# A change to a kernel

A Trainium2 kernel in raw Bass. Each change is traced through the code before it is run; then its result is given, and at the end why.

## The inputs

The reference program's inputs, by name, type and shape:

~~~text
x: float32 [2, 96, 96, 96]
L0_conv_in_proj_w: float32 [384, 96]
L0_conv_off1_w: float32 [192, 192, 3, 3]
L0_conv_off1_b: float32 [192]
L0_conv_bn_gamma: float32 [192]
L0_conv_bn_beta: float32 [192]
L0_conv_bn_mean: float32 [192]
L0_conv_bn_var: float32 [192]
L0_conv_off2_w: float32 [2, 192, 1, 1]
L0_conv_x_proj_weight: float32 [4, 38, 192]
L0_conv_dt_projs_weight: float32 [4, 192, 6]
L0_conv_dt_projs_bias: float32 [4, 192]
L0_conv_A_logs: float32 [768, 16]
L0_conv_Ds: float32 [768]
L0_conv_ln_gamma: float32 [192]
L0_conv_ln_beta: float32 [192]
L0_conv_out_proj_w: float32 [96, 192]
L1_conv_norm_g: float32 [96]
L1_conv_norm_b: float32 [96]
L1_conv_gate_w1: float32 [24, 96]
L1_conv_gate_b1: float32 [24]
L1_conv_gate_w2: float32 [4, 24]
L1_conv_gate_b2: float32 [4]
L1_conv_in_proj_w: float32 [384, 96]
L1_conv_conv_w: float32 [192, 1, 4]
L1_conv_conv_b: float32 [192]
L1_conv_x_proj_w: float32 [38, 192]
L1_conv_dt_proj_w: float32 [192, 6]
L1_conv_dt_proj_b: float32 [192]
L1_conv_A_log: float32 [192, 16]
L1_conv_D: float32 [192]
L1_conv_out_proj_w: float32 [96, 192]
L2_conv_in_proj_w: float32 [384, 96]
L2_conv_conv_w: float32 [192, 1, 3, 3]
L2_conv_conv_b: float32 [192]
L2_conv_x_proj_w: float32 [4, 38, 192]
L2_conv_dt_w: float32 [4, 192, 6]
L2_conv_dt_b: float32 [4, 192]
L2_conv_A_logs: float32 [768, 16]
L2_conv_Ds: float32 [768]
L2_conv_gn_gamma: float32 [192]
L2_conv_gn_beta: float32 [192]
L2_conv_out_proj_w: float32 [96, 192]
L3_conv_in_proj_w: float32 [96, 384]
L3_conv_conv_w: float32 [192, 1, 3, 3]
L3_conv_conv_b: float32 [192]
L3_conv_x_proj_weight: float32 [4, 192, 38]
L3_conv_dt_proj_weight: float32 [4, 192, 6]
L3_conv_dt_proj_bias: float32 [4, 192]
L3_conv_A_log: float32 [192, 16]
L3_conv_D_skip: float32 [192]
L3_conv_ln_gamma: float32 [192]
L3_conv_ln_beta: float32 [192]
L3_conv_out_proj_w: float32 [192, 96]
~~~

## The kernel

This version passes the check below. Parts that the changes do not touch are left out, as marked.

~~~python
from contextlib import ExitStack
import numpy as np
import concourse.bass as bass
from concourse import mybir
F32 = mybir.dt.float32
BF16 = mybir.dt.bfloat16
U16 = mybir.dt.uint16
ALU = mybir.AluOpType
ACT = mybir.ActivationFunctionType
P = 128
IMAGES = 2
CH = 96
HID = 192
TILES = 3
STATES = 16
# ... lines 16 to 19 left out
L = SIDE * SIDE
# ... lines 21 to 26 left out
BC_ROWS = 2 * IMAGES * STATES
DBL_ROWS = BC_ROWS + IMAGES * RANK
PARTS = 3
ONE = 1
RESET_DELTA = 1.0e30
class Phase:
# ... lines 33 to 41 left out
    def sb(self, name, shape, dt=F32):
        return self.stack.enter_context(self.nc.sbuf_tensor(f"{self.name}_{name}", shape, dt))
    def ps(self, name, shape, dt=F32):
        return self.stack.enter_context(self.nc.psum_tensor(f"{self.name}_{name}", shape, dt))
    def sem(self, name):
        self.sems.append(self.stack.enter_context(self.nc.semaphore(f"{self.name}_{name}")))
        self.fresh.append(self.sems[-1])
        return self.sems[-1]
# ... lines 50 to 64 left out
SUB = CHUNK // 3
# ... lines 66 to 98 left out
        x, scale, bias, loaded, stats = group_norm_head(nc, ph, x_d, w)
# ... lines 100 to 107 left out
        eye = ph.sb("eye", [P, P])
# ... lines 109 to 231 left out
    scale = ph.sb("scale", [CH, IMAGES])
# ... lines 233 to 235 left out
    loaded = ph.sem("x_loaded")
# ... lines 237 to 286 left out
def project(nc, l, x_d, w, xs_d, z_d, normed):
    with Phase(nc, f"proj{l}") as ph:
# ... lines 289 to 311 left out
        with ph.block() as block:
# ... lines 313 to 332 left out
            def _(a):
                if normed:
                    a.wait_ge(loaded, 32 + ONE)
                with a.Fori(0, STEPS // 2) as i:
                    for j in range(2):
                        a.wait_ge(z_psum, i * 2 + j + ONE)
                        for b in range(IMAGES):
# ... lines 340 to 342 left out
                            else:
                                last = nc.scalar.activation(xn[:, j, b, :], src, ACT.Identity, bias=bias[:, b:b + 1],
                                                            scale=scale[:, b:b + 1])
# ... lines 346 to 371 left out
def conv_depthwise(nc, l, w, xs_d, u_d):
    with Phase(nc, f"conv{l}") as ph:
# ... lines 374 to 381 left out
        loaded = ph.sem("loaded")
# ... lines 383 to 386 left out
        with ph.block() as block:
# ... lines 388 to 404 left out
            def _(t):
                t.wait_ge(loaded, 16 * (2 + TILES) + ONE)
                t.wait_ge(edges, 2 + ONE)
                with t.Fori(0, STEPS // 2) as i:
                    for j in range(2):
                        t.wait_ge(u_stored[j], i * 16 + ONE)
                        for m in range(TILES):
                            for tap in range(TAPS):
                                dy, dx = divmod(tap, 3)
                                last = nc.tensor.matmul(psum[j][:, m, 0:N], taps[:, tap, m // 2, :],
                                                        grid[:, m, bass.ds(i * (2 * ROWS) + (j * ROWS + dy), ROWS), dx:dx + SIDE],
                                                        start=(tap == 0), stop=(tap == TAPS - 1))
                        last.then_inc(conv_done, 1)
            @block.scalar
            def _(a):
                a.wait_ge(loaded, 16 * (2 + TILES) + ONE)
                with a.Fori(0, STEPS // 2) as i:
                    for j in range(2):
                        a.wait_ge(conv_done, i * 2 + (j + 1) + ONE)
                        for m in range(TILES):
                            last = nc.scalar.activation(u_o[:, j, m, :], psum[j][:, m, 0:N], ACT.Silu, bias=bias[:, m:m + 1])
                        last.then_inc(u_ready, 1)
def conv_sampled(nc, w, xs_d, u_d):
    with Phase(nc, "conv0") as ph:
# ... lines 429 to 434 left out
        scale = ph.sb("scale", [P, TILES])
# ... lines 436 to 449 left out
        loaded = ph.sem("loaded")
# ... lines 451 to 457 left out
        spread = ph.sem("spread")
# ... lines 459 to 463 left out
        with ph.block() as block:
            @block.sync
            def _(sp):
# ... lines 467 to 470 left out
                with sp.Fori(0, STEPS // 2) as i:
# ... lines 472 to 477 left out
            def _(g):
                g.memset(grid[:, :, 0, :], 0.0).then_inc(edges, 1)
                g.memset(grid[:, :, PADDED - 1, :], 0.0).then_inc(edges, 1)
                with g.Fori(0, STEPS // 2) as i:
                    for j in range(2):
                        g.wait_ge(tanh_done, i * 2 + (j + 1) + ONE)
                        g.wait_ge(spread, i * 6 + 3 * j + ONE)
                        g.sem_inc(passed, 1)
                        g.tensor_scalar(frac[:, 1, :], frac[:, 0, :], 0.5, 0.5, ALU.mult, ALU.add).then_inc(frac_ready, 1)
            @block.tensor
            def _(t):
                t.wait_ge(loaded, 16 * 7 + ONE)
                t.wait_ge(edges, 2 + ONE)
                with t.Fori(0, STEPS // 2) as i:
                    for j in range(2):
                        t.wait_ge(gelu_done, i * 6 + 3 * j + ONE)
                        for m in range(TILES):
                            n = 0
                            for tap in range(TAPS):
                                dy, dx = divmod(tap, 3)
                                for src, blk in FEEDS[m]:
                                    last = nc.tensor.matmul(p_conv[:, m, 0:N], taps[:, tap, blk, :],
# ... lines 500 to 502 left out
                        last.then_inc(conv_done, 1)
                        t.wait_ge(gelu_done, i * 6 + (3 * j + 3) + ONE)
                        for m in range(TILES):
                            last = nc.tensor.matmul(p_off[:, 0:N], off_w[:, m, :], gel[:, m, :], start=(m == 0), stop=(m == 2))
                        last.then_inc(off_done, 1)
                        t.wait_ge(frac_ready, i * 2 + (j + 1) + ONE)
                        for m in range(TILES):
                            v = 3 * j + m
                            t.wait_ge(lerp, i * (6 * STEP) + max(v - 1, 0) * STEP + ONE)
                            for axis in range(2):
                                last = nc.tensor.matmul(p_frac[v % 2][:, axis, 0:N], off_sel[:, axis, m, :], frac[:, 1, :],
                                                        start=True, stop=True)
                            last.then_inc(spread, 1)
            @block.scalar
            def _(a):
# ... lines 518 to 521 left out
                with a.Fori(0, STEPS // 2) as i:
                    for j in range(2):
                        a.wait_ge(conv_done, i * 2 + (j + 1) + ONE)
                        a.wait_ge(off_done, i * 2 + j + ONE)
                        for m in range(TILES):
                            nc.scalar.activation(gel[:, m, :], p_conv[:, m, 0:N], ACT.Gelu, bias=shift[:, m:m + 1],
                                                 scale=scale[:, m:m + 1]).then_inc(gelu_done, 1)
# ... lines 529 to 532 left out
            def _(d):
                nc.vector.memset(eps[:], 1e-5).then_inc(consts, 1)
                d.wait_ge(consts, 2 + ONE)
                nc.vector.reciprocal(scale[:], tmp[:]).then_inc(consts, 1)
                d.wait_ge(consts, 3 + ONE)
                nc.vector.tensor_tensor(scale[:], scale[:], bn[:, 1, :], ALU.mult).then_inc(consts, 1)
                nc.vector.tensor_tensor(shift[:], bn[:, 0, :], bn[:, 3, :], ALU.subtract).then_inc(consts, 1)
                d.wait_ge(consts, 5 + ONE)
                nc.vector.tensor_tensor(tmp[:], shift[:], scale[:], ALU.mult).then_inc(consts, 1)
                d.wait_ge(consts, 6 + ONE)
                nc.vector.tensor_tensor(shift[:], tmp[:], bn[:, 2, :], ALU.add).then_inc(consts, 1)
                d.wait_ge(loaded, 16 * 7 + ONE)
                d.wait_ge(edges, 2 + ONE)
                with d.Fori(0, STEPS // 2) as i:
                    for j in range(2):
                        for m in range(TILES):
# ... lines 549 to 558 left out
                            d.wait_ge(spread, i * 6 + (v + 1) + ONE)
                            d.wait_ge(lerp, s + 1 + ONE)
                            nc.vector.tensor_tensor(top[:], diff[:, 0:ROWS, :], fx, ALU.mult).then_inc(lerp, 1)
                            nc.vector.tensor_tensor(bot[:], diff[:, 1:ROWS + 1, :], fx, ALU.mult).then_inc(lerp, 1)
                            d.wait_ge(lerp, s + 2 + ONE)
                            nc.vector.tensor_tensor(top[:], top[:], here, ALU.add).then_inc(lerp, 1)
                            d.wait_ge(lerp, s + 3 + ONE)
                            nc.vector.tensor_tensor(bot[:], bot[:], below, ALU.add).then_inc(lerp, 1)
# ... lines 567 to 569 left out
                            nc.vector.tensor_tensor(bot[:], bot[:], fy, ALU.mult).then_inc(lerp, 1)
                            d.wait_ge(lerp, s + 7 + ONE)
                            d.wait_ge(u_stored[j], i * 16 + ONE)
                            nc.vector.tensor_tensor(u_o[:, j, m, :].rearrange("p (r c) -> p r c", c=SIDE), bot[:], top[:],
                                                    ALU.add).then_inc(lerp, 1)
def prepare(nc, l, w, map_d, map_cols, delta_d, du_d, bc_d, useq_d):
    with Phase(nc, f"prep{l}") as ph:
        causal = l == 1
        DW = CHUNK
# ... lines 579 to 596 left out
        delta = ph.sb("delta", [P, 2, DW])
        du = ph.sb("du", [P, 2, DW])
# ... lines 599 to 602 left out
        loaded = ph.sem("loaded")
# ... lines 604 to 631 left out
        with ph.block() as block:
            @block.sync
            def _(sp):
# ... lines 635 to 642 left out
                with sp.Fori(0, DIRS * CHUNKS // 2) as i:
                    for j in range(2):
# ... lines 645 to 648 left out
                        for part, (buf, ready) in enumerate(((hi, hi_ready), (mid, mid_ready), (lo, lo_ready))):
                            sp.wait_ge(ready, i * 2 + (j + 1) + ONE)
                            sp.sem_inc(sp_passed, 1)
                            rows = IMAGES * STATES
# ... lines 653 to 655 left out
                        for m in range(TILES):
# ... lines 657 to 659 left out
                            sp.dma_start(du_d[:, m, bass.ds(at, DW)], du[:, v % 2, :]).then_inc(du_stored[v % 2], 16)
                            if l == 0:
                                sp.wait_ge(reset_done, i * 6 + (v + 1) + ONE)
                            sp.dma_start(delta_d[:, m, bass.ds(at, DW)], delta[:, v % 2, :]).then_inc(delta_stored[v % 2], 16)
# ... lines 664 to 670 left out
            def _(g):
                g.wait_ge(loaded, 16 * n_loads + ONE)
                for k in range(DIRS):
# ... lines 674 to 676 left out
                    with g.Fori(0, CHUNKS // 2) as i:
# ... lines 678 to 698 left out
            def _(t):
                t.wait_ge(loaded, 16 * n_loads + ONE)
                for k in range(DIRS):
                    with t.Fori(0, CHUNKS // 2) as i:
                        for j in range(2):
                            it = i * 2 + (k * CHUNKS + j)
                            if causal:
                                t.wait_ge(raw_ready, it * TILES + TILES + ONE)
                                t.wait_ge(halo_ready, it * 2 + (k + 2) + ONE)
                                for m in range(TILES):
                                    for n in range(3):
                                        q = m * 3 + n
                                        t.wait_ge(useq_ready, it * 9 + max(q - 1, 0) + ONE)
                                        for tap in range(SEQ_TAPS):
                                            last = nc.tensor.matmul(p_conv[:, (q + j) % 2, 0:SUB], taps[:, tap, m // 2, :],
                                                                    raw[:, m, n * SUB + tap:n * SUB + tap + SUB],
                                                                    start=(tap == 0), stop=(tap == SEQ_TAPS - 1))
                                        last.then_inc(conv_done, 1)
# ... lines 717 to 721 left out
                            for n in range(3):
                                for m in range(TILES):
                                    last = nc.tensor.matmul(p_dbl[:, n, 0:SUB], wx[:, k, m, :], useq[:, j, m, n * SUB:(n + 1) * SUB],
                                                            start=(m == 0), stop=(m == 2))
                            last.then_inc(dbl_done, 1)
                            t.wait_ge(dtv_ready, it + 1 + ONE)
                            for m in range(TILES):
                                t.wait_ge(delta_ready, it * 3 + m + ONE)
                                for n in range(3):
                                    last = nc.tensor.matmul(p_dt[:, n, 0:SUB], wdt[BC_ROWS:DBL_ROWS, k, m, :],
                                                            dtv[BC_ROWS:DBL_ROWS, n * SUB:(n + 1) * SUB], start=True, stop=True)
                                last.then_inc(dt_done, 1)
            @block.scalar
            def _(a):
                a.wait_ge(loaded, 16 * n_loads + ONE)
                for k in range(DIRS):
                    with a.Fori(0, CHUNKS // 2) as i:
                        for j in range(2):
# ... lines 740 to 750 left out
                            nc.scalar.activation(dtv[BC_ROWS:DBL_ROWS, :].rearrange("p (n s) -> p n s", n=3),
                                                 p_dbl[BC_ROWS:DBL_ROWS, :, 0:SUB], ACT.Copy).then_inc(dtv_ready, 1)
                            a.wait_ge(bc_stored, it * 96 + ONE)
                            a.wait_ge(lo_ready, it + ONE)
                            nc.scalar.activation(hi[:].rearrange("p (n s) -> p n s", n=3), p_dbl[0:BC_ROWS, :, 0:SUB],
                                                 ACT.Copy).then_inc(hi_ready, 1)
                            a.wait_ge(rest_ready, it + 1 + ONE)
                            nc.scalar.activation(mid[:], rest[:], ACT.Copy).then_inc(mid_ready, 1)
                            for m in range(TILES):
                                v = 3 * j + m
                                a.wait_ge(capped, it * 3 + (m + 1) + ONE)
                                nc.scalar.activation(sp_b[:, v % 2, :], sp_b[:, v % 2, :], ACT.Exp).then_inc(exp_done, 1)
# ... lines 763 to 765 left out
            def _(d):
                d.sem_inc(du_ready, DU_FREE)
                d.wait_ge(loaded, 16 * n_loads + ONE)
                for k in range(DIRS):
                    with d.Fori(0, CHUNKS // 2) as i:
                        for j in range(2):
# ... lines 772 to 777 left out
                            nc.vector.tensor_tensor(lo[:], rest[:], mid[:], ALU.subtract).then_inc(lo_ready, 1)
                            for m in range(TILES):
                                v = 3 * j + m
                                x3 = p_dt[:, :, 0:SUB]
                                b = dtb[:, k, m:m + 1]
                                d.wait_ge(dt_done, it * 3 + (m + 1) + ONE)
                                d.wait_ge(delta_ready, it * 3 + m + ONE)
                                nc.vector.tensor_scalar(sp_b[:, v % 2, :].rearrange("p (n s) -> p n s", n=3), x3, b, 40.0,
                                                        ALU.add, ALU.min).then_inc(capped, 1)
                                d.wait_ge(log_done, it * 3 + (m + 1) + ONE)
                                uses = i * 48 + (k * (CHUNKS // 2) * 48 + 16 * (v // 2))
                                d.wait_ge(delta_stored[v % 2], uses + ONE)
                                d.wait_ge(du_stored[v % 2], uses + ONE)
                                nc.vector.scalar_tensor_tensor(out=delta[:, v % 2, :].rearrange("p (n s) -> p n s", n=3), in0=x3,
                                                               scalar=b, in1=sp_b[:, v % 2, :].rearrange("p (n s) -> p n s", n=3),
                                                               op0=ALU.add, op1=ALU.max).then_inc(delta_ready, 1)
                                d.wait_ge(delta_ready, it * 3 + (m + 1) + ONE)
                                nc.vector.tensor_tensor(du[:, v % 2, :], delta[:, v % 2, :], useq[:, j, m, :],
                                                        ALU.mult).then_inc(du_ready, 1)
                                if l == 0:
                                    d.wait_ge(du_ready, it * 3 + (DU_FREE + m + 1) + ONE)
                                    nc.vector.memset(delta[:, v % 2, :].rearrange("p (w n) -> p w n", n=WINDOW)[:, :, 0:1],
                                                     RESET_DELTA).then_inc(reset_done, 1)
STEP_T = 1024
SCAN_CHUNKS = L // STEP_T
UNROLL = 3
# ... lines 804 to 813 stand in the diff
        H = T // 2
        a_all = ph.sb("a_all", [P, DIRS, UNITS])
        a_cur = ph.sb("a_cur", [P, UNITS])
        sel = ph.sb("sel", [PARTS * IMAGES * STATES, UNITS, P], BF16)
        eye = ph.sb("eye", [P, P])
        delta = ph.sb("delta", [P, UNROLL, TILES, T])
        du = ph.sb("du", [P, UNROLL, TILES, T])
        bc = ph.sb("bc", [PARTS * IMAGES * STATES, UNROLL, 2, T], BF16)
        da = ph.sb("da", [P, DA_SLOTS, T])
# ... lines 823 to 828 stand in the diff
        p_y = ph.ps("p_y", [P, T])
        consts = ph.sem("consts")
        a_ready = ph.sem("a_ready")
# ... lines 832 to 841 stand in the diff
        y_ready = ph.sem("y_ready")
        y_stored = ph.sem("y_stored")
# ... lines 844 to 857 stand in the diff
                sp.dma_start(a_all[:], w["alog"]).then_inc(consts, 16)
                sp.dma_start(sel[:].bitcast(U16), w["sel"]).then_inc(consts, 16)
                sp.dma_start(eye[:], w["eye"]).then_inc(consts, 16)
                def load(at, s):
                    sp.dma_start(delta[:, s], delta_d[:, :, bass.ds(at, T)]).then_inc(loaded[s], 16)
                    sp.dma_start(du[:, s], du_d[:, :, bass.ds(at, T)]).then_inc(loaded[s], 16)
                    sp.dma_start(bc[:, s], bc_d[:, :, bass.ds(at, T)].rearrange("t r n -> r t n")).then_inc(loaded[s], 16)
                def store(g, at):
                    sp.wait_ge(y_ready, g * TILES + TILES + ONE)
                    sp.dma_start(y_d[:, :, bass.ds(at, T)], y[:]).then_inc(y_stored, 16)
                for s in range(UNROLL):
                    load(s * T, s)
# ... lines 870 to 876 stand in the diff
                sp.wait_ge(y_stored, 16 * ALL + ONE)
            @block.gpsimd
            def _(g):
                with g.Fori(0, DIRS) as k:
                    g.wait_ge(scanned, k * (SCAN_CHUNKS * UNITS) + ONE)
                    g.wait_ge(state_ready, k * ((SCAN_CHUNKS + 1) * UNITS) + ONE)
                    g.sem_inc(passed, 1)
# ... lines 884 to 894 stand in the diff
                nc.scalar.activation(a_all[:], a_all[:], ACT.Exp).then_inc(a_ready, 1)
                with a.Fori(0, DIRS) as k:
                    a.wait_ge(a_ready, k + 1 + ONE)
                    a.wait_ge(da_ready, k * (SCAN_CHUNKS * UNITS) + ONE)
                    nc.scalar.activation(a_cur[:], a_all[:, bass.ds(k, 1), :].rearrange("p k u -> p (k u)"), ACT.Copy,
# ... lines 900 to 991 stand in the diff
        DW = CHUNK
        acc = ph.sb("acc", [P, 2, L])
        dskip = ph.sb("dskip", [P, TILES, DIRS])
        dsum = ph.sb("dsum", [P, TILES])
        y = ph.sb("y", [P, 2, DW])
        if gated:
            us = ph.sb("us", [P, 2, DW])
            gate = ph.sb("gate", [IMAGES * DIRS, L])
            gsel = ph.sb("gsel", [IMAGES * DIRS, DIRS, TILES, P])
            p_gate = [ph.ps(f"p_gate{j}", [P, 3, 512]) for j in range(2)]
        BN = 512
        NBN = L // BN
        if stat_d is not None:
            bn = ph.sb("bn", [P, NBN, 6])
            mv = ph.sb("mv", [P, TILES, 2])
        consts = ph.sem("consts")
        u_loaded = [ph.sem(f"u_loaded{m}") for m in range(TILES)]
        y_loaded = [ph.sem(f"y_loaded{j}") for j in range(2)]
        skip = ph.sem("skip")
        gated_y = ph.sem("gated_y")
        spread = ph.sem("spread")
        added = ph.sem("added")
        stats = ph.sem("stats")
        stored = [ph.sem(f"stored{m}") for m in range(TILES)]
        stat_stored = ph.sem("stat_stored")
# ... lines 1017 to 1020 left out
        with ph.block() as block:
            @block.sync
            def _(sp):
# ... lines 1024 to 1027 left out
                for m in range(TILES):
# ... lines 1029 to 1032 left out
                    with sp.Fori(0, PER // 2) as i:
# ... lines 1034 to 1048 left out
            if gated:
                @block.tensor
                def _(t):
                    t.wait_ge(consts, 48 + ONE)
                    for m in range(TILES):
                        for k in range(DIRS):
                            with t.Fori(0, CHUNKS // 2) as i:
                                for j in range(2):
# ... lines 1057 to 1059 left out
                                    for n in range(3):
# ... lines 1061 to 1071 left out
                                        last = nc.tensor.matmul(p_gate[j][:, n, 0:SUB], gsel[:, k, m, :], blk, start=True, stop=True)
                                    last.then_inc(spread, 1)
            @block.vector
            def _(d):
                d.sem_inc(added, 2 * PAIRS)
                d.wait_ge(consts, (48 if gated else 16) + ONE)
                nc.vector.tensor_reduce(dsum[:], dskip[:], mybir.AxisListType.X, ALU.add).then_inc(skip, 1)
                d.wait_ge(skip, 1 + ONE)
                for m in range(TILES):
# ... lines 1081 to 1085 left out
                    else:
                        d.wait_ge(u_loaded[m], 16 + ONE)
                        nc.vector.tensor_scalar(acc[:, m % 2, :], acc[:, m % 2, :], dsum[:, m:m + 1], None, ALU.mult).then_inc(skip, 1)
                    d.wait_ge(skip, m + 2 + ONE)
                    for k in range(DIRS):
                        with d.Fori(0, CHUNKS // 2) as i:
                            for j in range(2):
                                it = i * 2 + ((m * DIRS + k) * CHUNKS + j)
                                d.wait_ge(y_loaded[j], i * Y_LOADS + ((m * DIRS + k) * (CHUNKS // 2) + 1) * Y_LOADS + ONE)
                                if gated:
                                    nc.vector.scalar_tensor_tensor(out=y[:, j, :], in0=us[:, j, :], scalar=dskip[:, m, k:k + 1],
                                                                   in1=y[:, j, :], op0=ALU.mult, op1=ALU.add).then_inc(gated_y, 1)
                                    d.wait_ge(gated_y, it * 2 + 1 + ONE)
                                    d.wait_ge(spread, it + 1 + ONE)
# ... lines 1100 to 1103 left out
                                    nc.vector.tensor_tensor(y3, y3, g3, ALU.mult).then_inc(gated_y, 1)
                                    d.wait_ge(gated_y, it * 2 + 2 + ONE)
                                d.wait_ge(added, it * PAIRS + 2 * PAIRS + ONE)
                                for dst, src in walk_pairs(walks[k], i * 2 + j, grid, y[:, j, :]):
                                    nc.vector.tensor_tensor(dst, dst, src, ALU.add).then_inc(added, 1)
# ... lines 1109 to 1117 left out
def finish(nc, l, w, x_d, ym_d, z_d, stat_d, out_d):
    with Phase(nc, f"fin{l}") as ph:
# ... lines 1120 to 1143 left out
        loaded = [ph.sem(f"loaded{j}") for j in range(2)]
# ... lines 1145 to 1158 left out
        LOADS = 48
        with ph.block() as block:
            @block.sync
            def _(sp):
# ... lines 1163 to 1175 left out
                with sp.Fori(0, STEPS // 2 - 1) as i:
# ... lines 1177 to 1184 left out
            def _(t):
                t.wait_ge(consts, 16 * N_CONST + ONE)
                if stat_d is not None:
                    t.wait_ge(head, 3 + ONE)
                    for m in range(TILES):
                        for n, (src, blk) in enumerate(FEED_AVG[m]):
                            last = nc.tensor.matmul(p_a[:, m, 0:2], avg[:, blk, :], mv[:, src, :], start=(n == 0),
                                                    stop=(n == len(FEED_AVG[m]) - 1))
                    last.then_inc(head, 1)
                with t.Fori(0, STEPS // 2) as i:
                    for j in range(2):
                        it = i * 2 + j
                        if layer_norm:
                            t.wait_ge(loaded[j], i * LOADS + LOADS + ONE)
                            t.wait_ge(centred, it + ONE)
                            for m in range(TILES):
                                for n, (src, blk) in enumerate(FEED_AVG[m]):
                                    last = nc.tensor.matmul(p_a[:, m, 0:N], avg[:, blk, :], ym[:, j, src, :], start=(n == 0),
                                                            stop=(n == len(FEED_AVG[m]) - 1))
                            last.then_inc(mean_done, 1)
                            t.wait_ge(squared, it + 1 + ONE)
                            t.wait_ge(dev_done, it + ONE)
                            for m in range(TILES):
                                for n, (src, blk) in enumerate(FEED_AVG[m]):
                                    last = nc.tensor.matmul(p_b[:, m, 0:N], avg[:, blk, :], sq[:, src, :], start=(n == 0),
                                                            stop=(n == len(FEED_AVG[m]) - 1))
                            last.then_inc(var_done, 1)
                        t.wait_ge(gated, it + 1 + ONE)
                        t.wait_ge(out_ready, it + ONE)
                        for b in range(IMAGES):
                            nc.tensor.matmul(p_o[:, b, 0:N], wo[:, 0, :], t_[:, b, :], start=True, stop=False)
                            last = nc.tensor.matmul(p_o[:, b, 0:N], wo[:, 1 + b, :], t_[:, 2, :], start=False, stop=True)
                        last.then_inc(projected, 1)
            @block.scalar
            def _(a):
# ... lines 1220 to 1225 left out
                with a.Fori(0, STEPS // 2) as i:
                    for j in range(2):
                        it = i * 2 + j
                        if layer_norm:
# ... lines 1230 to 1236 left out
                            for m in range(TILES):
                                last = nc.scalar.activation(yc[:, m, :], yc[:, m, :], ACT.Identity, bias=gb[:, 1, m:m + 1],
                                                            scale=gb[:, 0, m:m + 1])
                                last.then_inc(affine, 1)
                        elif stat_d is not None:
                            a.wait_ge(loaded[j], i * LOADS + LOADS + ONE)
                            a.wait_ge(gated, it + ONE)
                            for m in range(TILES):
                                nc.scalar.activation(yc[:, m, :], ym[:, j, m, :], ACT.Identity, bias=sft[:, m:m + 1],
                                                     scale=scl[:, m:m + 1]).then_inc(affine, 1)
            @block.vector
            def _(d):
                nc.vector.memset(eps[:], 1e-6 if l == 2 else 1e-5).then_inc(head, 1)
                if stat_d is not None:
                    d.wait_ge(consts, 16 * N_CONST + ONE)
                    nc.vector.tensor_tensor(s1[:], mv[:, :, 0], mv[:, :, 0], ALU.mult).then_inc(head, 1)
                    d.wait_ge(head, 2 + ONE)
                    nc.vector.tensor_tensor(mv[:, :, 1], mv[:, :, 1], s1[:], ALU.add).then_inc(head, 1)
# ... lines 1255 to 1257 left out
                    nc.vector.tensor_tensor(s1[:], gmv[:, :, 0], gmv[:, :, 0], ALU.mult).then_inc(head, 1)
# ... lines 1259 to 1263 left out
                    nc.vector.tensor_tensor(scl[:], scl[:], gb[:, 0, :], ALU.mult).then_inc(head, 1)
                    d.wait_ge(head, 10 + ONE)
                    nc.vector.tensor_tensor(s1[:], scl[:], gmv[:, :, 0], ALU.mult).then_inc(head, 1)
                    d.wait_ge(head, 11 + ONE)
                    nc.vector.tensor_tensor(sft[:], gb[:, 1, :], s1[:], ALU.subtract).then_inc(head, 1)
                with d.Fori(0, STEPS // 2) as i:
                    for j in range(2):
                        it = i * 2 + j
                        d.wait_ge(loaded[j], i * LOADS + LOADS + ONE)
                        src = yc
                        if layer_norm:
# ... lines 1275 to 1280 left out
                            nc.vector.tensor_tensor(yc[:], yc[:], sq[:], ALU.mult).then_inc(normed, 1)
                            d.wait_ge(affine, i * 6 + (3 * j + 3) + ONE)
                            y_in = yc[:]
                        elif stat_d is not None:
# ... lines 1285 to 1289 left out
                        nc.vector.tensor_tensor(t_[:], y_in, z[:, j], ALU.mult).then_inc(gated, 1)
                        d.wait_ge(projected, it + 1 + ONE)
                        d.wait_ge(stored[j], i * 16 + ONE)
                        nc.vector.tensor_tensor(o[:, j], x[:, j], p_o[:, :, 0:N], ALU.add).then_inc(out_ready, 1)
def program(nc, w, x_in, x_out, layers):
    def dram(name, shape, dt=F32):
        return nc.dram_tensor(name, shape, dt, kind="Internal").ap()
# ... lines 1297 to 1301 left out
    bc_d = dram("bc_d", [2, PARTS * IMAGES * STATES, DIRS * L], BF16)
# ... lines 1303 to 1310 left out
    for n, l in enumerate(layers):
# ... lines 1312 to 1320 left out
        elif l != 1:
# ... lines 1322 to 1354 left out
def in_proj_layout(m):
    out = np.zeros((CH, 2, 3, P), np.float32)
    for half in range(2):
        part = m[:, half * HID:(half + 1) * HID]
        out[:, half, 0] = part[:, LO]
        out[:, half, 1, :HH] = part[:, HI]
        out[:, half, 2, HH:] = part[:, HI]
    return out
def x_proj_layout(m):
    out = np.zeros((P, DIRS, TILES, DBL_ROWS), np.float32)
    for k in range(DIRS):
        dt, b, c = m[k, :RANK].T, m[k, RANK:RANK + STATES].T, m[k, RANK + STATES:].T
        for img in range(IMAGES):
            rows = slice(0, P), slice(img * HH, (img + 1) * HH)
            for part, width, base in ((b, STATES, 0), (c, STATES, 2 * STATES), (dt, RANK, 4 * STATES)):
# ... lines 1370 to 1373 left out
def dt_layout(m):
    out = np.zeros((IMAGES * RANK, DIRS, TILES, P), np.float32)
    for k in range(DIRS):
        for img in range(IMAGES):
            rows = slice(img * RANK, (img + 1) * RANK)
            out[rows, k, img, :] = m[k, LO].T
# ... lines 1380 to 1387 left out
def constants():
# ... lines 1389 to 1393 left out
    sel = np.zeros((PARTS, IMAGES, STATES, TILES, STATES, P), np.float32)
# ... lines 1395 to 1491 left out
~~~

## The check

Each version is built for the chip and then run in the instruction-level simulator with its race detector on. The run must end, and the outputs must be finite and agree with the reference within bounds. A version can fail by a data race, a semaphore race, a deadlock, NaN or inf, wrong values, a read of memory that it has not written, or a refusal by the build. The simulator fills memory that was never written with NaN and refuses most reads of bytes that still belong to an earlier tile. The race detector takes semaphore waits and drains, with what follows from them, as order. Queue order serves between TensorE's matmuls and transposes, except in the row-tile case below; on another engine it does not order a compute instruction's write after an earlier compute instruction's read, whatever the distance. It also counts as data races, when nothing orders them, two engines on one PSUM bank and 32-partition quadrant, reads included; two matmuls from different row tiles of one tiling mode into one bank and quadrant; and two Pool instructions in which different Q7 cores both read or both write the same 16 partitions, the cores being counted from each operand's start partition. A wait on an engine's compute instruction covers its earlier compute instructions. Most reads of SBUF or PSUM bytes last written under another tensor's name are refused, padding included.

## Change 1, to the kernel above

~~~diff
--- before.py
+++ after.py
@@ -804,10 +804,17 @@
 UNITS = TILES * STATES
 DA_SLOTS = 3
 DBU_SLOTS = 3
-H_SLOTS = 4
-HC_SLOTS = 4
+H_SLOTS = 6
+HC_SLOTS = 6
+C_SLOTS = 2
 BANK_SLOTS = 3
-REDUCE_LAG = 4
+REDUCE_LAG = 5
+EVAC_AT = 5
+ROUND = UNROLL * UNITS
+def on_pool(u):
+    return u % 3 != 2
+def pool_units(u):
+    return (u // 3) * 2 + min(u % 3, 2)
 def scan(nc, l, w, delta_d, du_d, bc_d, y_d):
     with Phase(nc, f"scan{l}") as ph:
         T = STEP_T
@@ -823,6 +830,7 @@
         dbu = ph.sb("dbu", [P, DBU_SLOTS, T])
         h = ph.sb("h", [P, H_SLOTS, T])
         hc = ph.sb("hc", [P, HC_SLOTS, T])
+        c_sb = ph.sb("c_sb", [P, C_SLOTS, T])
         y = ph.sb("y", [P, TILES, T])
         state = ph.sb("state", [P, UNITS])
         spread = [ph.ps(f"spread{s}", [P, T]) for s in range(BANK_SLOTS)]
@@ -832,10 +840,13 @@
         loaded = [ph.sem(f"loaded{s}") for s in range(UNROLL)]
         da_ready = ph.sem("da_ready")
         b_spread = ph.sem("b_spread")
-        c_spread = ph.sem("c_spread")
+        c_spread_pool = ph.sem("c_spread_pool")
+        c_spread_vec = ph.sem("c_spread_vec")
+        c_copied = ph.sem("c_copied")
         dbu_ready = ph.sem("dbu_ready")
         scanned = ph.sem("scanned")
-        hc_ready = ph.sem("hc_ready")
+        hc_vector = ph.sem("hc_vector")
+        hc_pool = ph.sem("hc_pool")
         state_ready = ph.sem("state_ready")
         passed = ph.sem("passed")
         reduced = ph.sem("reduced")
@@ -844,14 +855,25 @@
         LOADS = 3 * 16
         ROUNDS = SCAN_CHUNKS // UNROLL
         ALL = DIRS * SCAN_CHUNKS
+        R_POOL = pool_units(ROUND)
+        R_VEC = ROUND - R_POOL
         order = []
-        for s in range(UNITS + 2):
-            if s < UNITS:
+        for s in range(ROUND + 2):
+            if s < ROUND:
                 order.append(("b", s))
-            if s >= 2:
+            if 1 <= s <= ROUND and on_pool(s - 1):
+                order.append(("c", s - 1))
+            if s >= 2 and not on_pool(s - 2):
                 order.append(("c", s - 2))
-        slot_of = {item: n % BANK_SLOTS for n, item in enumerate(order)}
+        place = {item: n for n, item in enumerate(order)}
         assert len(order) % BANK_SLOTS == 0
+        def bank(kind, u):
+            return spread[place[(kind, u)] % BANK_SLOTS][:]
+        def wait_product(eng, u, round_pool, round_vec):
+            if on_pool(u):
+                eng.wait_ge(hc_pool, round_pool + (pool_units(u) + 1) + ONE)
+            else:
+                eng.wait_ge(hc_vector, round_vec + (u - pool_units(u) + 1) + ONE)
         with ph.block() as block:
             @block.sync
             def _(sp):
@@ -870,7 +892,6 @@
                 with sp.Fori(0, ALL // UNROLL - 1) as i:
                     for s in range(UNROLL):
                         store(i * UNROLL + s, i * (UNROLL * T) + s * T)
-                        sp.wait_ge(hc_ready, i * (UNROLL * UNITS) + (s + 1) * UNITS + ONE)
                         load(i * (UNROLL * T) + (s + UNROLL) * T, s)
                 for s in range(UNROLL):
                     store(ALL - UNROLL + s, (ALL - UNROLL + s) * T)
@@ -884,11 +905,19 @@
                     g.memset(state[:], 0.0).then_inc(state_ready, UNITS)
                     g.wait_ge(state_ready, k * ((SCAN_CHUNKS + 1) * UNITS) + UNITS + ONE)
                     g.sem_inc(passed, 1)
-                    with g.Fori(0, SCAN_CHUNKS) as c:
-                        for u in range(UNITS):
-                            g.wait_ge(scanned, k * (SCAN_CHUNKS * UNITS) + c * UNITS + (u + 1) + ONE)
+                    with g.Fori(0, ROUNDS) as r:
+                        q = k * (SCAN_CHUNKS * UNITS) + r * ROUND
+                        q_pool = k * (ROUNDS * R_POOL) + r * R_POOL
+                        for u in range(ROUND):
+                            g.wait_ge(scanned, q + (u + 1) + ONE)
                             g.sem_inc(passed, 1)
-                            g.tensor_copy(state[:, u:u + 1], h[:, u % H_SLOTS, T - 1:T]).then_inc(state_ready, 1)
+                            g.tensor_copy(state[:, u % UNITS:u % UNITS + 1], h[:, u % H_SLOTS, T - 1:T]).then_inc(state_ready, 1)
+                            if on_pool(u):
+                                n = pool_units(u)
+                                g.wait_ge(reduced, q + max(u - HC_SLOTS + 1, 0) + ONE)
+                                g.wait_ge(c_copied, q_pool + (n + 1) + ONE)
+                                nc.gpsimd.tensor_tensor(hc[:, u % HC_SLOTS, :], c_sb[:, n % C_SLOTS, :], h[:, u % H_SLOTS, :],
+                                                        ALU.mult).then_inc(hc_pool, 1)
             @block.scalar
             def _(a):
                 a.wait_ge(consts, 48 + ONE)
@@ -900,92 +929,117 @@
                                          scale=-1.0).then_inc(a_ready, 1)
                     a.wait_ge(a_ready, k + 2 + ONE)
                     with a.Fori(0, ROUNDS) as r:
-                        for s in range(UNROLL):
-                            g = k * SCAN_CHUNKS + r * UNROLL + s
-                            q = k * (SCAN_CHUNKS * UNITS) + r * (UNROLL * UNITS) + s * UNITS
-                            def evacuate(m):
-                                a.wait_ge(reduced, q + (m + 1) * STATES + ONE)
-                                if m == 0:
-                                    a.wait_ge(y_stored, g * 16 + ONE)
-                                nc.scalar.activation(y[:, m, :], p_y[:], ACT.Copy).then_inc(y_ready, 1)
-                            a.wait_ge(loaded[s], k * (LOADS * ROUNDS) + r * LOADS + LOADS + ONE)
-                            for u in range(UNITS):
-                                m = u // STATES
+                        q = k * (SCAN_CHUNKS * UNITS) + r * ROUND
+                        q_pool = k * (ROUNDS * R_POOL) + r * R_POOL
+                        chunks = k * SCAN_CHUNKS + r * UNROLL
+                        def evacuate(t):
+                            a.wait_ge(reduced, q + (t + 1) * STATES + ONE)
+                            if t % TILES == 0:
+                                a.wait_ge(y_stored, chunks * 16 + 16 * (t // TILES) + ONE)
+                            nc.scalar.activation(y[:, t % TILES, :], p_y[:], ACT.Copy).then_inc(y_ready, 1)
+                        def copy_c(u):
+                            n = pool_units(u)
+                            a.wait_ge(c_spread_pool, q_pool + (n + 1) + ONE)
+                            a.wait_ge(hc_pool, q_pool + max(n - C_SLOTS + 1, 0) + ONE)
+                            nc.scalar.activation(c_sb[:, n % C_SLOTS, :], bank("c", u), ACT.Copy).then_inc(c_copied, 1)
+                        for u in range(ROUND + 1):
+                            if u < ROUND:
+                                s, v = divmod(u, UNITS)
+                                if v == 0:
+                                    a.wait_ge(loaded[s], k * (LOADS * ROUNDS) + r * LOADS + LOADS + ONE)
                                 a.wait_ge(scanned, q + max(u - DA_SLOTS + 1, 0) + ONE)
-                                nc.scalar.activation(da[:, u % DA_SLOTS, :], delta[:, s, m, :], ACT.Exp,
-                                                     scale=a_cur[:, u:u + 1]).then_inc(da_ready, 1)
-                                if u % STATES == REDUCE_LAG + 1 and u > STATES:
-                                    evacuate(m - 1)
-                            evacuate(TILES - 1)
+                                nc.scalar.activation(da[:, u % DA_SLOTS, :], delta[:, s, v // STATES, :], ACT.Exp,
+                                                     scale=a_cur[:, v:v + 1]).then_inc(da_ready, 1)
+                            if u >= 1 and on_pool(u - 1):
+                                copy_c(u - 1)
+                            if u % STATES == EVAC_AT and u > STATES:
+                                evacuate(u // STATES - 1)
+                        evacuate(UNROLL * TILES - 1)
             @block.tensor
             def _(t):
                 t.wait_ge(consts, 48 + ONE)
                 with t.Fori(0, DIRS) as k:
                     with t.Fori(0, ROUNDS) as r:
-                        for s in range(UNROLL):
-                            g = k * SCAN_CHUNKS + r * UNROLL + s
-                            q = k * (SCAN_CHUNKS * UNITS) + r * (UNROLL * UNITS) + s * UNITS
-                            t.wait_ge(loaded[s], k * (LOADS * ROUNDS) + r * LOADS + LOADS + ONE)
-                            def make(kind, u):
-                                n = order.index((kind, u))
-                                if n < BANK_SLOTS:
-                                    t.wait_ge(hc_ready, q + ONE)
+                        q = k * (SCAN_CHUNKS * UNITS) + r * ROUND
+                        q_pool = k * (ROUNDS * R_POOL) + r * R_POOL
+                        q_vec = k * (ROUNDS * R_VEC) + r * R_VEC
+                        tiles = k * (SCAN_CHUNKS * TILES) + r * (UNROLL * TILES)
+                        def make(kind, u):
+                            n = place[(kind, u)]
+                            if kind == "b" and u % UNITS == 0:
+                                t.wait_ge(loaded[u // UNITS], k * (LOADS * ROUNDS) + r * LOADS + LOADS + ONE)
+                            if n < BANK_SLOTS:
+                                was, v = order[len(order) - BANK_SLOTS + n]
+                                assert was == "c" or v < ROUND
+                                t.wait_ge(c_copied, q_pool + ONE)
+                                t.wait_ge(hc_vector, q_vec + ONE)
+                            else:
+                                was, v = order[n - BANK_SLOTS]
+                                if was == "b":
+                                    t.wait_ge(dbu_ready, q + (v + 1) + ONE)
+                                elif on_pool(v):
+                                    t.wait_ge(c_copied, q_pool + (pool_units(v) + 1) + ONE)
                                 else:
-                                    was, v = order[n - BANK_SLOTS]
-                                    t.wait_ge(dbu_ready if was == "b" else hc_ready, q + (v + 1) + ONE)
-                                for half in range(2):
-                                    last = nc.tensor.matmul(spread[slot_of[(kind, u)]][:, half * H:(half + 1) * H], sel[:, u, :],
-                                                            bc[:, s, 0 if kind == "b" else 1, half * H:(half + 1) * H],
-                                                            start=True, stop=True)
-                                last.then_inc(b_spread if kind == "b" else c_spread, 1)
-                            def reduce(u):
-                                m, n = divmod(u, STATES)
-                                if n == 0:
-                                    t.wait_ge(y_ready, g * TILES + m + ONE)
-                                t.wait_ge(hc_ready, q + (u + 1) + ONE)
-                                for half in range(2):
-                                    last = nc.tensor.matmul(p_y[:, half * H:(half + 1) * H], eye[:],
-                                                            hc[:, u % HC_SLOTS, half * H:(half + 1) * H],
-                                                            start=(n == 0), stop=(n == STATES - 1))
-                                last.then_inc(reduced, 1)
-                            for step in range(UNITS + REDUCE_LAG):
-                                if step < UNITS:
-                                    make("b", step)
-                                if 2 <= step < UNITS + 2:
-                                    make("c", step - 2)
-                                if step >= REDUCE_LAG:
-                                    reduce(step - REDUCE_LAG)
+                                    t.wait_ge(hc_vector, q_vec + (v - pool_units(v) + 1) + ONE)
+                            for half in range(2):
+                                last = nc.tensor.matmul(bank(kind, u)[:, half * H:(half + 1) * H], sel[:, u % UNITS, :],
+                                                        bc[:, u // UNITS, 0 if kind == "b" else 1, half * H:(half + 1) * H],
+                                                        start=True, stop=True)
+                            last.then_inc(b_spread if kind == "b" else c_spread_pool if on_pool(u) else c_spread_vec, 1)
+                        def reduce(u):
+                            n = u % STATES
+                            if n == 0:
+                                t.wait_ge(y_ready, tiles + u // STATES + ONE)
+                            wait_product(t, u, q_pool, q_vec)
+                            for half in range(2):
+                                last = nc.tensor.matmul(p_y[:, half * H:(half + 1) * H], eye[:],
+                                                        hc[:, u % HC_SLOTS, half * H:(half + 1) * H],
+                                                        start=(n == 0), stop=(n == STATES - 1))
+                            last.then_inc(reduced, 1)
+                        for step in range(ROUND + REDUCE_LAG):
+                            if step < ROUND:
+                                make("b", step)
+                            if 1 <= step <= ROUND and on_pool(step - 1):
+                                make("c", step - 1)
+                            if 2 <= step < ROUND + 2 and not on_pool(step - 2):
+                                make("c", step - 2)
+                            if step >= REDUCE_LAG:
+                                reduce(step - REDUCE_LAG)
             @block.vector
             def _(d):
                 with d.Fori(0, DIRS) as k:
                     with d.Fori(0, ROUNDS) as r:
-                        for s in range(UNROLL):
-                            q = k * (SCAN_CHUNKS * UNITS) + r * (UNROLL * UNITS) + s * UNITS
-                            kept = k * ((SCAN_CHUNKS + 1) * UNITS) + r * (UNROLL * UNITS) + (s + 1) * UNITS
-                            d.wait_ge(loaded[s], k * (LOADS * ROUNDS) + r * LOADS + LOADS + ONE)
-                            def times_b(u):
-                                d.wait_ge(b_spread, q + (u + 1) + ONE)
-                                nc.vector.tensor_tensor(dbu[:, u % DBU_SLOTS, :], spread[slot_of[("b", u)]][:],
-                                                        du[:, s, u // STATES, :], ALU.mult).then_inc(dbu_ready, 1)
-                            def recur(u):
-                                d.wait_ge(da_ready, q + (u + 1) + ONE)
-                                d.wait_ge(dbu_ready, q + (u + 1) + ONE)
-                                d.wait_ge(state_ready, kept + max(u - H_SLOTS + 1, 0) + ONE)
-                                nc.vector.tensor_tensor_scan(h[:, u % H_SLOTS, :], da[:, u % DA_SLOTS, :], dbu[:, u % DBU_SLOTS, :],
-                                                             state[:, u:u + 1], ALU.mult, ALU.add).then_inc(scanned, 1)
-                            def times_c(u):
-                                d.wait_ge(c_spread, q + (u + 1) + ONE)
-                                d.wait_ge(scanned, q + (u + 1) + ONE)
-                                d.wait_ge(reduced, q + max(u - HC_SLOTS + 1, 0) + ONE)
-                                nc.vector.tensor_tensor(hc[:, u % HC_SLOTS, :], spread[slot_of[("c", u)]][:],
-                                                        h[:, u % H_SLOTS, :], ALU.mult).then_inc(hc_ready, 1)
-                            for step in range(UNITS + 2):
-                                if step < UNITS:
-                                    times_b(step)
-                                if 1 <= step <= UNITS:
-                                    recur(step - 1)
-                                if step >= 2:
-                                    times_c(step - 2)
+                        q = k * (SCAN_CHUNKS * UNITS) + r * ROUND
+                        q_vec = k * (ROUNDS * R_VEC) + r * R_VEC
+                        kept = k * ((SCAN_CHUNKS + 1) * UNITS) + r * ROUND + UNITS
+                        def times_b(u):
+                            s, v = divmod(u, UNITS)
+                            if v == 0:
+                                d.wait_ge(loaded[s], k * (LOADS * ROUNDS) + r * LOADS + LOADS + ONE)
+                            d.wait_ge(b_spread, q + (u + 1) + ONE)
+                            d.wait_ge(scanned, q + max(u - DBU_SLOTS + 1, 0) + ONE)
+                            nc.vector.tensor_tensor(dbu[:, u % DBU_SLOTS, :], bank("b", u), du[:, s, v // STATES, :],
+                                                    ALU.mult).then_inc(dbu_ready, 1)
+                        def recur(u):
+                            d.wait_ge(da_ready, q + (u + 1) + ONE)
+                            d.wait_ge(dbu_ready, q + (u + 1) + ONE)
+                            d.wait_ge(state_ready, kept + max(u - H_SLOTS + 1, 0) + ONE)
+                            d.wait_ge(reduced, q + max(u - H_SLOTS + 1, 0) + ONE)
+                            nc.vector.tensor_tensor_scan(h[:, u % H_SLOTS, :], da[:, u % DA_SLOTS, :], dbu[:, u % DBU_SLOTS, :],
+                                                         state[:, u % UNITS:u % UNITS + 1], ALU.mult, ALU.add).then_inc(scanned, 1)
+                        def times_c(u):
+                            d.wait_ge(c_spread_vec, q_vec + (u - pool_units(u) + 1) + ONE)
+                            d.wait_ge(scanned, q + (u + 1) + ONE)
+                            d.wait_ge(reduced, q + max(u - HC_SLOTS + 1, 0) + ONE)
+                            nc.vector.tensor_tensor(hc[:, u % HC_SLOTS, :], bank("c", u), h[:, u % H_SLOTS, :],
+                                                    ALU.mult).then_inc(hc_vector, 1)
+                        for step in range(ROUND + 2):
+                            if step < ROUND:
+                                times_b(step)
+                            if 1 <= step <= ROUND:
+                                recur(step - 1)
+                            if step >= 2 and not on_pool(step - 2):
+                                times_c(step - 2)
 def merge(nc, l, w, u_d, useq_d, gate_d, y_d, ym_d, stat_d):
     with Phase(nc, f"merge{l}") as ph:
         gated = l == 1
~~~

### Trace

1. The hunks in order.
   - Constants: `H_SLOTS` and `HC_SLOTS` go 4 to 6, `C_SLOTS = 2` is new, `REDUCE_LAG` goes 4 to 5, and `EVAC_AT`, `on_pool`, `pool_units` and `ROUND` are added.
   - Buffers: `c_sb` is new in SBUF.
   - Semaphores: `c_spread` and `hc_ready` are each split in two; `c_copied` is new.
   - `order` now spans a round of three chunks.
   - Sync loses the `hc_ready` wait before `load`.
   - Pool gains the C product for two units in three.
   - Scalar gains `copy_c`; evacuation is re-indexed by round.
   - Tensor and vector loops are re-indexed by round, `times_b` gains a `scanned` wait and `recur` gains a `reduced` wait.

2. Counts. UNITS = 48, so ROUND = 144. `pool_units(144)` = 48*2 + 0 = 96, so R_POOL = 96 and R_VEC = 48. `pool_units` gives 0,1,2,2,3,4,4 for u = 0..6, the number of pool units before u. For u = 2 the vector index is 2-2+1 = 1, and for u = 143 it is 143-96+1 = 48. Both agree with one increment per vector product.

3. Space. In bytes per partition: sel 12288, eye 512, delta and du 36864 each, bc 12288, da and dbu 12288 each, h and hc 24576 each, c_sb 8192, y 12288, state and a_cur 192 each. That is 193408, plus `a_all` at 192 per direction. The SBUF page of the Trainium skill gives about 208 KiB usable, 212992, so the sum is more than 15 KiB below the limit for a handful of directions. PSUM is three `spread` tensors of two banks plus `p_y` of two: eight, as before.

4. Bank order. `order` begins b0,b1,c0,b2,c1,b3,b4,c3,c2,b5,c4,b6. From a = 1 the places are b(3a) at 6a-1, b(3a+1) at 6a, c(3a) at 6a+1, c(3a-1) at 6a+2, b(3a+2) at 6a+3, c(3a+1) at 6a+4. It ends b143, c142, c143 at 285 to 287. Length 288 divides by 3. The tensor loop issues b(step), the pool c(step-1), then the vector c(step-2): the same sequence.

5. Does a matmul overwrite a bank still being read? At n = 5, b3 waits `c_copied` 1 for c0; at n = 11, b6 waits `hc_vector` 1 for c2; at n = 40, c19 waits for c18's copy. At n < 3 the previous occupants are b143, c142 and c143. The waits are `c_copied` at q_pool and `hc_vector` at q_vec, the whole preceding round. b143's reader `times_b(143)` precedes `times_c(143)` on the vector queue, and a wait covers an engine's earlier instructions. Each reader waits its own spread count, so no two engines meet in one bank.

6. `c_sb`. ACT writes slot n%2 after `hc_pool` reaches n-1, which covers product n-2, the last reader. Pool reads after `c_copied` reaches n+1. 96 is even, so slots carry over, and n = 0 and 1 wait for all of the previous round. The first read follows a write under that name.

7. `h` and `hc`. `recur(6)` waits `state_ready` at kept+1, unit 0's copy, and `reduced` 1; `reduce(0)` waited for product 0 on `hc_pool`. So copy and product have both read slot 0. For u up to 5 the wait is for all of the earlier round, and 144 % 6 = 0. Both writers of `hc` wait `reduced` at u-5, so `reduce(u-6)` has finished. Vector and Pool write different slots, and PE waits for the right counter by `on_pool`.

8. `state`. Unit 48 reads column 0 after `state_ready` reaches kept+43 = 91 plus base; unit 0's copy made 49. Pool overwrites the column only after `scanned` reports that scan. All copies span 128 partitions, so each Q7 core stays on its own partitions. The memset at a new direction waits for all scans and copies.

9. `da` and `dbu` have three slots: both wait `scanned` at u-2, so `recur(u-3)` is done. 144 % 3 = 0, and `scanned` at q closes the round boundary.

10. The removed sync wait. Can `load` overwrite data in use? `store` waits `y_ready` at 3g+3, set by the evacuation of chunk g's last tile, which waited `reduced` for all 48 units. The last unit of each chunk, 47, 95 or 143, is a vector unit, so its `hc_vector` covers every `times_b` reading `du`. PE's own earlier matmuls reading `bc` are covered by `reduced`; ACT's `Exp` reads of `delta` precede its evacuation. The chain replaces the wait.

11. Deadlock in the steady state. Vector step u+1 issues `times_b(u+1)` before `recur(u)`. It needs PE to pass `reduce(u-5)` in step u. That needs product u-5: on vector it came at step u-3; on Pool it needs `scanned` u-4, a copy from ACT iteration u-4, and earlier reductions. None needs `recur(u)`. b(3a) waits `times_c(3a-4)`, issued at vector step 3a-2, ahead of `times_b(3a)`. c(3a-1) at PE step 3a+1 waits `times_b(3a)`, which needs only `scanned` 3a-2. `recur(u)` wants `reduce(u-6)`, in PE step u-1. No cycle.

12. ACT as a blocker. At u = 21, `evacuate(0)` wants `reduced` 16, that is `reduce(15)` at PE step 20. Step 20 makes b20, needing `times_b(19)`, and c19, needing the copy of c18, done in ACT iteration 19. Product 15 needs the copy from iteration 16. All are before the block. `reduce(16)` at step 21 waits for the evacuation, which is then free. `evacuate(3)` at u = 69 waits for chunk 0's store, released by `evacuate(2)` at u = 53. At the round's end, iteration 144 has no copy since 143 is a vector unit, and `evacuate(8)` waits for `reduce(143)` at step 148, which nothing later on ACT feeds.

13. `loaded[1]` at u = 48 in the next round follows the store of the prior round's second chunk, whose last evacuation came at u = 101 of that round. No hang there.

14. Semaphores. Each new one is incremented by one engine in order, and is made by `ph.sem`, which adds it to `fresh` like the others with the ONE offset. The code that uses `fresh` is left out. `y_stored` has one store in flight, since the next chunk's first evacuation waits for it.

15. Legality. The Pool product reads `c_sb` and `h` and writes `hc`, all SBUF; it avoids PSUM, which the PSUM page forbids to GpSimd. ACT reads PSUM and writes SBUF. Vector products have one PSUM input each. Pool's two consecutive waits precede the product without a `passed` increment; the printed lines show no dependence on that increment.

16. Weighing. The riskiest new access is Pool's read of `h` late in a slot's life, closed by `d.wait_ge(reduced, q + max(u - H_SLOTS + 1, 0) + ONE)`. The dropped load wait closes through `y_ready`. No fault was found; the forecast is a pass, with residual risk in unseen lines.

Verdict before the run: it passes the check (chance of passing: 85 in 100).

### Result

The version passed the check.

## Why change 1 passed

A near version failed with a data race:

~~~text
RaceCondition: Single-core race (core 0)
WRITE(scan0_dbu) without proper synchronization with prior op READ(scan0_dbu) which is DVE instruction #1103, but this WRITE is only synchronized with DVE instructions through #1102.
[cut]
~~~

From that version to this one (the hunks that bear on the fault; 5 others are left out):

~~~diff
--- before.py
+++ after.py
@@ -1016,4 +1018,5 @@
                                 d.wait_ge(loaded[s], k * (LOADS * ROUNDS) + r * LOADS + LOADS + ONE)
                             d.wait_ge(b_spread, q + (u + 1) + ONE)
+                            d.wait_ge(scanned, q + max(u - DBU_SLOTS + 1, 0) + ONE)
                             nc.vector.tensor_tensor(dbu[:, u % DBU_SLOTS, :], bank("b", u), du[:, s, v // STATES, :],
                                                     ALU.mult).then_inc(dbu_ready, 1)
~~~

The version passes because every buffer keeps an explicit semaphore order between its last reader and its next writer. The easiest place to break was `dbu`: `times_b(u)` rewrites the slot that `recur(u-3)` read, both on the vector engine.

The check states the deciding rule: queue order there does not order a write after an earlier read.

In the old kernel every step from 2 on ran `times_c`. Its `d.wait_ge(scanned, q + (u + 1) + ONE)`, for unit u-3, covered that read before `times_b(u)`. The change moves two products in three to Pool, so that wait vanishes from most vector steps. The line that replaces it is `d.wait_ge(scanned, q + max(u - DBU_SLOTS + 1, 0) + ONE)`.

The near version lacks that line, and its message names a write of `scan0_dbu` against a read in DVE #1103, ordered only through #1102. A likely pair is `times_b(3)` against `recur(0)`. `recur(1)` waits `dbu_ready` 2, which reaches `times_b(1)`, the instruction just before `recur(0)`. Units such as 4 are open in the same way: b4's bank wait reaches `times_b(2)`, and `recur(1)` follows it. The message does not name the unit.

On a chip. No chip run of this version is shown, and a pass in the simulator leaves that open.

The trace in hindsight. The forecast was right. Step 9 decided it: `dbu` waits `scanned` at u-2, so `recur(u-3)` is done, which is exactly the order the near version lacked. It did not note that the old protection came from the `scanned` wait in `times_c`. Step 11 is false in "needs only `scanned` 3a-2": `times_b(3a)` also waits `b_spread` 3a+1, though that spread is issued earlier on PE, so no cycle follows. The other numbers recount correctly. Step 14 rested on the left-out code that uses `fresh`; the pass settles that doubt for the checker, along with Pool's product without its own `passed` increment in step 15.

To carry over. When work moves from one engine to another, list the waits that leave with it and check whether they also ordered a later slot rewrite against an earlier read on the old engine, since this check does not accept vector queue order for that.
